# A change to a kernel

A Trainium2 kernel in Tile. Each change is traced through the code before it is run; then its result is given, and at the end why.

## The inputs

From the reference program:

~~~python
kernel_name = 'mk_conv_attn_hybrid_d2_conv_nchw256_7828d5'
~~~

The reference program's inputs, by name, type and shape:

~~~text
x: float32 [8, 256, 32, 32]
L0_conv_w_qkv: float32 [256, 1536]
L0_conv_b_qkv: float32 [1536]
L0_conv_w_out: float32 [512, 256]
L0_conv_b_out: float32 [256]
L1_attn_W: float32 [256, 256]
L1_ffn_router_w: float32 [8, 256]
L1_ffn_w1: float32 [8, 256, 256]
L1_ffn_b1: float32 [8, 256]
L1_ffn_w2: float32 [8, 256, 256]
L1_ffn_b2: float32 [8, 256]
~~~

## The kernel

This version passes the check below.

~~~python
from contextlib import ExitStack, nullcontext
import concourse.bass as bass
import concourse.tile as tile
from concourse import mybir
from concourse.bass import ts
from concourse.masks import make_identity
from concourse._compat import with_exitstack
from concourse.ap import dram_disjoint_views
F32 = mybir.dt.float32
I32 = mybir.dt.int32
AF = mybir.ActivationFunctionType
ALU = mybir.AluOpType
AX = mybir.AxisListType
@with_exitstack
def kernel_body(
    ctx: ExitStack,
    tc: tile.TileContext,
    x: bass.AP,
    w_qkv: bass.AP,
    b_qkv: bass.AP,
    w_out: bass.AP,
    b_out: bass.AP,
    W: bass.AP,
    router_w: bass.AP,
    w1: bass.AP,
    b1: bass.AP,
    w2: bass.AP,
    b2: bass.AP,
    out: bass.AP,
):
    nc = tc.nc
    P = 128
    B, C, S = x.shape
    E, D, FF = w1.shape
    INNER = w_out.shape[0]
    DK = 64
    SCALE = DK ** (-0.5)
    NCC = C // P
    NT = S // P
    NH2 = S // 512
    NPAIR = INNER // P
    NFC = FF // P
    GROUPS = [list(range(B - 1))]
    R = 2
    BR = R * P
    WROW = NCC * FF + NFC * D + NFC + D
    NWB = 3
    NXB = NWB + 1
    dram = ctx.enter_context(tc.tile_pool(name="dram", bufs=1, space=bass.MemoryType.DRAM))
    const = ctx.enter_context(tc.tile_pool(name="const", bufs=1))
    one = ctx.enter_context(tc.tile_pool(name="one", bufs=1))
    two = ctx.enter_context(tc.tile_pool(name="two", bufs=2))
    four = ctx.enter_context(tc.tile_pool(name="four", bufs=4))
    expp = ctx.enter_context(tc.tile_pool(name="expp", bufs=6))
    small = ctx.enter_context(tc.tile_pool(name="small", bufs=6))
    rowp = ctx.enter_context(tc.tile_pool(name="rowp", bufs=3))
    keep = ctx.enter_context(tc.tile_pool(name="keep", bufs=8))
    ps_big = ctx.enter_context(tc.tile_pool(name="ps_big", bufs=3, space=bass.MemoryType.PSUM))
    ps_acc = ctx.enter_context(tc.tile_pool(name="ps_acc", bufs=2, space=bass.MemoryType.PSUM))
    def big(name):
        return ps_big.tile([P, 1024], F32, tag="big", name=name)
    def acc(name):
        return ps_acc.tile([P, 512], F32, tag="acc", name=name)
    scrap = const.tile([P, 512], F32, name="scrap")
    nc.vector.memset(scrap, 0.0)
    ps = acc("ps_idle")
    for _ in range(3):
        nc.tensor.matmul(ps, scrap[:, :P], scrap, start=True, stop=True)
    def load_x(b):
        xT = two.tile([P, NCC, S], F32, tag="xT", name=f"xT_{b}")
        nc.sync.dma_start(xT, x[b].rearrange("(cc p) s -> p cc s", p=P))
        return xT
    wqkv = const.tile([P, NCC, 3, INNER], F32, name="wqkv")
    w_raw = one.tile([P, NCC, 3 * INNER], F32, tag="res", name="w_raw")
    next_x = two.tile([P, NCC, S], F32, tag="xT", name="xT_0")
    for cc in range(NCC):
        nc.sync.dma_start(next_x[:, cc, :], x[0, ts(cc, P), :])
        nc.sync.dma_start(w_raw[:, cc, :], w_qkv[ts(cc, P), :])
    for t in (2, 0, 1):
        for cc in range(NCC):
            copy = nc.scalar.copy if cc == 0 else nc.vector.tensor_copy
            copy(
                wqkv[:, cc, t, :].rearrange("p (h d) -> p h d", d=DK),
                w_raw[:, cc, :].rearrange("p (h t d) -> p h t d", t=3, d=DK)[:, :, t, :],
            )
    b_src = b_qkv.rearrange("(h t d) -> t h d", t=3, d=DK)
    b_rows = two.tile([NPAIR, 2, P], F32, tag="xb", name="b_rows")
    for t in range(2):
        nc.sync.dma_start(
            b_rows[:, t, :].rearrange("g (h d) -> g h d", d=DK),
            b_src[t].rearrange("(g h) d -> g h d", h=2),
        )
    b_v = const.tile([P, INNER], F32, name="b_v")
    nc.sync.dma_start(
        b_v.rearrange("p (h d) -> p h d", d=DK), b_src[2].partition_broadcast(P)
    )
    wo = const.tile([P, NPAIR, C], F32, name="wo")
    nc.sync.dma_start(wo, w_out.rearrange("(g p) c -> p g c", p=P))
    b_o = const.tile([P, C], F32, name="b_o")
    nc.sync.dma_start(b_o, b_out.partition_broadcast(P))
    W_rows = two.tile([P, NCC, D], F32, tag="tr", name="W_rows")
    nc.gpsimd.dma_start(W_rows, W.rearrange("(ec p) d -> p ec d", p=P))
    r_rows = two.tile([E, D], F32, tag="hb", name="r_rows")
    nc.gpsimd.dma_start(r_rows, router_w)
    b1_rows = four.tile([E * NFC, P], F32, tag="vs", name="b1_rows")
    nc.gpsimd.dma_start(b1_rows, b1.rearrange("e (fc p) -> (e fc) p", p=P))
    ident = const.tile([P, P], F32, name="ident")
    make_identity(nc, ident)
    rank = const.tile([P, NT, E], F32, name="rank")
    for e in range(E):
        nc.gpsimd.memset(rank[:, :, e : e + 1], float(E - e))
    e_iota = const.tile([P, E], F32, name="e_iota")
    nc.gpsimd.iota(
        e_iota, [[1, E]], base=0, channel_multiplier=0, allow_small_or_imprecise_dtypes=True
    )
    NBMAX = max(2 * len(g) * S // BR + E - 1 for g in GROUPS)
    b_iota = const.tile([P, NBMAX], F32, name="b_iota")
    nc.gpsimd.iota(
        b_iota, [[1, NBMAX]], base=0, channel_multiplier=0, allow_small_or_imprecise_dtypes=True
    )
    p_iota = const.tile([P, 1], F32, name="p_iota")
    nc.gpsimd.iota(
        p_iota, [[1, 1]], base=0, channel_multiplier=1, allow_small_or_imprecise_dtypes=True
    )
    r_iota = const.tile([P, 1], F32, name="r_iota")
    nc.gpsimd.iota(
        r_iota, [[1, 1]], base=0, channel_multiplier=R, allow_small_or_imprecise_dtypes=True
    )
    ones = const.tile([P, P], F32, name="ones")
    nc.gpsimd.memset(ones, 1.0)
    before = const.tile([P, P], F32, name="before")
    nc.gpsimd.affine_select(
        before,
        ones,
        pattern=[[1, P]],
        base=0,
        channel_multiplier=-1,
        compare_op=ALU.is_gt,
        fill=0.0,
    )
    later = const.tile([P, E, NT], F32, name="later")
    nc.gpsimd.memset(later, 1.0)
    nc.gpsimd.memset(later[:, :, 0:1], 0.0)
    wpack = dram.tile([E * P, WROW], F32, name="wpack")
    wbs = [const.tile([P, WROW], F32, name=f"wb_{i}") for i in range(NWB)]
    ps = acc("ps_bqk")
    for t in range(2):
        nc.tensor.transpose(ps[:, ts(t, NPAIR)], b_rows[:, t, :], ident[:NPAIR, :NPAIR])
    b_qk = const.tile([P, 2, NPAIR], F32, name="b_qk")
    nc.vector.tensor_copy(b_qk.rearrange("p t g -> p (t g)"), ps[:, : 2 * NPAIR])
    b_qks = const.tile([P, 2, NPAIR], F32, name="b_qks")
    nc.vector.tensor_scalar_mul(b_qks[:, 0, :], b_qk[:, 0, :], SCALE)
    nc.vector.tensor_copy(b_qks[:, 1, :], b_qk[:, 1, :])
    ps = acc("ps_W")
    for ec in range(NCC):
        for dc in range(NCC):
            nc.tensor.transpose(
                ps[:, dc * D + ec * P : dc * D + (ec + 1) * P], W_rows[:, ec, ts(dc, P)], ident
            )
    WT = const.tile([P, NCC, D], F32, name="WT")
    nc.vector.tensor_copy(WT.rearrange("p dc e -> p (dc e)"), ps)
    ps = acc("ps_r")
    for dc in range(NCC):
        nc.tensor.transpose(ps[:, ts(dc, E)], r_rows[:, ts(dc, P)], ident[:E, :E])
    NG, GC = 4, P // 4
    rT = const.tile([P, NCC, GC], F32, name="rT")
    nc.vector.memset(rT, 0.0)
    nc.vector.tensor_copy(rT[:, :, :E], ps[:, : NCC * E].rearrange("p (dc e) -> p dc e", e=E))
    ps = acc("ps_b1")
    nc.tensor.transpose(ps[:, : E * NFC], b1_rows, ident[: E * NFC, : E * NFC])
    b1T = const.tile([P, E * NFC], F32, name="b1T")
    nc.vector.tensor_copy(b1T, ps[:, : E * NFC])
    def bcast(t, n):
        return t.unsqueeze(2).to_broadcast([P, NT, n])
    def layer_norm(t, dst, eps, name):
        mv = small.tile([P, NT, 2], F32, tag="mv", name=f"mv_{name}")
        for i in range(NT):
            st = small.tile([P, nc.vector.BN_STATS_DIM], F32, tag="st", name=f"st_{name}_{i}")
            nc.vector.bn_stats(st, t[:, i, :])
            nc.vector.bn_aggr(mv[:, i, :], st)
        rstd = small.tile([P, NT], F32, tag="rstd", name=f"rstd_{name}")
        nc.vector.tensor_scalar_add(rstd, mv[:, :, 1], eps)
        nc.scalar.activation(rstd, rstd, AF.Sqrt)
        nc.vector.reciprocal(rstd, rstd)
        for i in range(NT):
            nc.vector.tensor_scalar(
                dst[:, i, :], t[:, i, :], mv[:, i, 0:1], rstd[:, i : i + 1], ALU.subtract, ALU.mult
            )
    def to_channels(t, dst, name):
        for cc in range(NCC):
            pt = big(f"pt_{name}_{cc}")
            for i in range(NT):
                nc.tensor.transpose(pt[:, ts(i, P)], t[:, i, ts(cc, P)], ident)
            nc.vector.tensor_copy(dst[:, cc, :], pt)
    def prepare():
        zero = wbs[0][:, : 2 * D]
        with tc.issue_after(evicted[0, 0, 1].ins):
            nc.vector.memset(zero, 0.0)
        def fill(group):
            per = E * group.cap // (2 * P)
            return [
                nc.sync.dma_start(
                    group.rows.rearrange("(p c r) d -> p c (r d)", p=P, r=2)[:, c : c + 32],
                    zero.unsqueeze(1).to_broadcast([P, 32, 2 * D]),
                )
                for c in range(0, per, 32)
            ]
        first = fill(groups[0])[0]
        with tc.issue_after(first.ins):
            pack()
    def pack():
        wp = wpack.rearrange("(e p) c -> e p c", p=P)
        for dc in range(NCC):
            nc.sync.dma_start(
                wp[:, :, ts(dc, FF)], w1.rearrange("e (dc p) f -> dc e p f", p=P)[dc]
            )
        at = NCC * FF
        for fc in range(NFC):
            nc.sync.dma_start(
                wp[:, :, at + fc * D : at + (fc + 1) * D],
                w2.rearrange("e (fc p) d -> fc e p d", p=P)[fc],
            )
        at += NFC * D
        nc.sync.dma_start(
            wpack.rearrange("(e p) c -> p e c", p=P)[:, :, at : at + NFC],
            b1T.rearrange("p (e fc) -> p e fc", fc=NFC),
        )
        at += NFC
        for e in range(E):
            nc.sync.dma_start(wp[e, :, at : at + D], b2[e].partition_broadcast(P))
    evicted = {}
    def evict(dst, pq, g, t, scalar):
        scale = SCALE if t == 0 else 1.0
        if scalar:
            return nc.scalar.activation(
                dst, pq, AF.Identity, bias=b_qks[:, t, g : g + 1], scale=scale
            )
        return nc.vector.tensor_scalar(
            dst, pq, b_qk[:, t, g : g + 1], scale, ALU.add, ALU.mult
        )
    def project(b, xT, g, t, scalar=False):
        pq = big(f"pqk_{b}_{g}_{t}")
        dst = two.tile([P, S], F32, tag=f"qk{t}", name=f"qk{t}_{b}_{g}")
        for n in range(NH2):
            for cc in range(NCC):
                mm = nc.tensor.matmul(
                    pq[:, ts(n, 512)],
                    wqkv[:, cc, t, ts(g, P)],
                    xT[:, cc, ts(n, 512)],
                    start=(cc == 0),
                    stop=(cc == NCC - 1),
                )
                if n > 0:
                    tc.declare_no_dep(mm.ins, evicted[b, g, t].ins, reason="the other bank")
            evicted[b, g, t] = evict(dst[:, ts(n, 512)], pq[:, ts(n, 512)], g, t, scalar)
        return dst
    class Begin:
        def __init__(self, b, xT):
            self.b, self.xT = b, xT
            self.v = None
            self.qks = [[]]
            self.todo = list(range(NT))
        def values(self, n, single=False):
            b = self.b
            if self.v is None:
                self.v = one.tile([P, NT, INNER], F32, tag="v", name=f"v_{b}")
            now, self.todo = self.todo[:n], self.todo[n:]
            if single:
                pvs = [acc(f"pv_{b}_{i}") for i in now]
            else:
                pv = big(f"pv_{b}_{now[0]}")
                pvs = [pv[:, ts(at, 512)] for at in range(n)]
            for i, pv in zip(now, pvs):
                for cc in range(NCC):
                    nc.tensor.matmul(
                        pv,
                        self.xT[:, cc, ts(i, P)],
                        wqkv[:, cc, 2, :],
                        start=(cc == 0),
                        stop=(cc == NCC - 1),
                    )
            for i, pv in zip(now, pvs):
                nc.vector.tensor_add(self.v[:, i, :], pv, b_v)
        def project(self, scalar):
            t = len(self.qks[0])
            self.qks[0].append(project(self.b, self.xT, 0, t, scalar))
        def at(self, place):
            if place == "norm 1" or place == "norm 2":
                self.project(True)
            self.values(1)
        def all(self):
            for _ in range(3):
                self.values(2)
            for _ in range(2):
                self.project(False)
        def rest(self):
            assert len(self.todo) == 2
            self.values(2, single=True)
    def nothing(_):
        pass
    def layer0(b, xT, begun, routing):
        v, qks = begun.v, begun.qks
        array = None
        res = one.tile([P, NPAIR, S], F32, tag="res", name=f"res_{b}")
        steps = [(g, j) for g in range(NPAIR) for j in range(NT)]
        LAG = 2
        seconds = {}
        pss, firsts, nmaxes, exps, sums, vss = {}, {}, {}, {}, {}, {}
        po = None
        def score(at, h, n):
            g, j = steps[at]
            q, k = qks[g]
            if n == 0:
                pss[at, h] = big(f"psc_{b}_{g}_{j}_{h}")
            r = slice(h * DK, (h + 1) * DK)
            mm = nc.tensor.matmul(
                pss[at, h][:, ts(n, 512)], k[r, ts(j, P)], q[r, ts(n, 512)], start=True, stop=True
            )
            if n == 1:
                tc.declare_no_dep(mm.ins, firsts.pop((at, h)).ins, reason="the other bank")
        def first_max(at, h):
            g, j = steps[at]
            nmax = small.tile([P, 1], F32, tag="nmax1", name=f"nmax1_{b}_{g}_{j}_{h}")
            firsts[at, h] = nc.vector.tensor_reduce(
                nmax, pss[at, h][:, ts(0, 512)], AX.X, ALU.max, negate=True
            )
            nmaxes[at, h] = nmax
        def soften(at, h):
            g, j = steps[at]
            ps = pss.pop((at, h))
            if h == 0:
                sums[at] = small.tile([P, 2], F32, tag="sums", name=f"sums_{b}_{g}_{j}")
            nmax = small.tile([P, 1], F32, tag="nmax", name=f"nmax_{b}_{g}_{j}_{h}")
            seconds[h] = nc.vector.tensor_scalar(
                scrap,
                ps[:, ts(1, 512)],
                -1.0,
                nmaxes.pop((at, h)),
                ALU.mult,
                ALU.min,
                accum_out=nmax,
            )
            ex = expp.tile([P, 1024], F32, tag="exps", name=f"ex_{b}_{g}_{j}_{h}")
            nc.scalar.activation(
                ex, ps, AF.Exp, bias=nmax, scale=1.0, accum_out=sums[at][:, h : h + 1]
            )
            exps[at, h] = ex
            if h == 1:
                rs = small.tile([P, 2], F32, tag="rs", name=f"rs_{b}_{g}_{j}")
                nc.vector.reciprocal(rs, sums.pop(at))
                vs = four.tile([P, 2, DK], F32, tag="vs", name=f"vs_{b}_{g}_{j}")
                nc.vector.tensor_mul(
                    vs,
                    v[:, j, ts(g, P)].rearrange("p (h d) -> p h d", d=DK),
                    rs.unsqueeze(2).to_broadcast([P, 2, DK]),
                )
                vss[at] = vs
        def gather_values(at):
            nonlocal po
            g, j = steps[at]
            if j == 0:
                po = [acc(f"po_{b}_{g}_{n}") for n in range(NH2)]
            vs = vss.pop(at)
            exs = [exps.pop((at, h)) for h in range(2)]
            for n in range(NH2):
                for h in range(2):
                    mm = nc.tensor.matmul(
                        po[n][h * DK : (h + 1) * DK, :],
                        vs[:, h, :],
                        exs[h][:, ts(n, 512)],
                        start=(j == 0),
                        stop=(j == NT - 1),
                    )
            if j == NT - 1:
                for n in range(NH2):
                    nc.scalar.copy(res[:, g, ts(n, 512)], po[n])
            return mm
        last = len(steps) - 1
        for at in range(last + LAG + 1):
            if at <= last:
                score(at, 0, 0)
            if 0 < at <= last + 1:
                score(at - 1, 1, 1)
                soften(at - 1, 1)
            if at <= last:
                with tc.issue_after(seconds[1].ins) if 1 in seconds else nullcontext():
                    first_max(at, 0)
                score(at, 0, 1)
                score(at, 1, 0)
                soften(at, 0)
                with tc.issue_after(seconds[0].ins):
                    first_max(at, 1)
            if at == 0:
                begun.rest()
                next(routing, None)
            if at >= LAG:
                array = gather_values(at - LAG)
            if at <= last:
                g, j = steps[at]
                if g + 1 < NPAIR and j in (3, 5):
                    if j == 3:
                        qks.append([])
                    qks[g + 1].append(project(b, xT, g + 1, len(qks[g + 1])))
                if array is not None:
                    with tc.issue_after(firsts[at, 1].ins), tc.issue_after(array.ins):
                        next(routing, None)
        for _ in routing:
            pass
        t1 = one.tile([P, NT, C], F32, tag="t1", name=f"t1_{b}")
        n = 1024 // C
        for i in range(0, NT, n):
            pt = big(f"pt_x_{b}_{i}")
            for j in range(n):
                for cc in range(NCC):
                    nc.tensor.transpose(
                        pt[:, j * C + cc * P : j * C + (cc + 1) * P], xT[:, cc, ts(i + j, P)], ident
                    )
            nc.vector.tensor_add(
                t1[:, i : i + n, :],
                pt.rearrange("p (j c) -> p j c", c=C),
                b_o.unsqueeze(1).to_broadcast([P, n, C]),
            )
        for i in range(NT):
            pr = acc(f"pr_{b}_{i}")
            for g in range(NPAIR):
                nc.tensor.matmul(
                    pr[:, :C], res[:, g, ts(i, P)], wo[:, g, :], start=(g == 0), stop=(g == NPAIR - 1)
                )
            nc.vector.tensor_add(t1[:, i, :], pr[:, :C], t1[:, i, :])
        return t1
    def attend(b, t1, fill, step=nothing):
        n1 = one.tile([P, NT, D], F32, tag="n", name=f"n1_{b}")
        layer_norm(t1, n1, 1e-5, f"a{b}")
        fill("norm 1")
        nT = one.tile([P, NCC, S], F32, tag="nT", name=f"nT_{b}")
        to_channels(n1, nT, f"n1_{b}")
        fill("normed 1")
        xa = one.tile([P, NCC, S], F32, tag="xa", name=f"xa_{b}")
        for ec in range(NCC):
            px = big(f"px_{b}_{ec}")
            for dc in range(NCC):
                for n in range(NH2):
                    nc.tensor.matmul(
                        px[:, ts(n, 512)],
                        WT[:, dc, ts(ec, P)],
                        nT[:, dc, ts(n, 512)],
                        start=(dc == 0),
                        stop=(dc == NCC - 1),
                    )
            nc.vector.tensor_copy(xa[:, ec, :], px)
        t2 = t1
        def scores(i):
            psc = big(f"ps1_{b}_{i}")
            for ec in range(NCC):
                for n in range(NH2):
                    nc.tensor.matmul(
                        psc[:, ts(n, 512)],
                        xa[:, ec, ts(i, P)],
                        nT[:, ec, ts(n, 512)],
                        start=(ec == 0),
                        stop=(ec == NCC - 1),
                    )
            nmax = small.tile([P, 1], F32, tag="nmax", name=f"nmax_{b}_{i}")
            nc.vector.tensor_reduce(nmax, psc, AX.X, ALU.max, negate=True)
            ex = expp.tile([P, 1024], F32, tag="exps", name=f"ex1_{b}_{i}")
            ssum = small.tile([P, 1], F32, tag="ssum", name=f"ssum_{b}_{i}")
            nc.scalar.activation(ex, psc, AF.Exp, bias=nmax, scale=1.0, accum_out=ssum)
            return ex, ssum
        def mix(i, ex, ssum):
            if i == NT - 1:
                fill("last weights")
            pt = big(f"pa_{b}_{i}")
            for m in range(NT):
                nc.tensor.transpose(pt[:, ts(m, P)], ex[:, ts(m, P)], ident)
            aT = two.tile([P, S], F32, tag="tr", name=f"aT_{b}_{i}")
            nc.vector.tensor_copy(aT, pt)
            if i == NT - 1:
                fill("last products")
            py = acc(f"py_{b}_{i}")
            for m in range(NT):
                nc.tensor.matmul(
                    py[:, :D], aT[:, ts(m, P)], n1[:, m, :], start=(m == 0), stop=(m == NT - 1)
                )
            rs = small.tile([P, 1], F32, tag="rs1", name=f"rs1_{b}_{i}")
            nc.vector.reciprocal(rs, ssum)
            mixed = nc.vector.scalar_tensor_tensor(
                t2[:, i, :], py[:, :D], rs, t1[:, i, :], ALU.mult, ALU.add
            )
            with tc.issue_after(mixed.ins):
                step(i)
        pending = None
        for i in range(NT):
            now = (i, *scores(i))
            if pending is not None:
                mix(*pending)
            pending = now
        mix(*pending)
        return t2
    def logits(b, nT):
        pl = acc(f"pl_{b}")
        n = S // NG
        for dc in range(NCC):
            for g in range(NG):
                nc.tensor.matmul(
                    pl[ts(g, GC), :n],
                    rT[:, dc, :],
                    nT[:, dc, ts(g, n)],
                    start=(dc == 0),
                    stop=(dc == NCC - 1),
                )
        lT = two.tile([P, n], F32, tag="hb", name=f"lT_{b}")
        nc.scalar.copy(lT, pl[:, :n])
        return lT
    def gates(b, lT):
        def tmp(tag):
            return small.tile([P, NT, E], F32, tag=tag, name=f"{tag}_{b}", bufs=1)
        def col(tag):
            return small.tile([P, NT], F32, tag=tag, name=f"{tag}_{b}", bufs=1)
        n = S // NG
        pt = acc(f"plT_{b}")
        for j in range(n // P):
            nc.tensor.transpose(pt[:, ts(j, P)], lT[:, ts(j, P)], ident)
        l = tmp("g_l")
        nc.vector.tensor_copy(
            l.rearrange("p (g j) e -> p j g e", g=NG),
            pt[:, :n].rearrange("p (j g e) -> p j g e", g=NG, e=GC)[:, :, :, :E],
        )
        yield
        m = col("g_m")
        nc.vector.tensor_reduce(m, l, AX.X, ALU.max)
        p = tmp("g_p")
        nc.vector.tensor_sub(p, l, bcast(m, E))
        nc.scalar.activation(p, p, AF.Exp)
        yield
        z = col("g_z")
        nc.vector.tensor_reduce(z, p, AX.X, ALU.add)
        nc.vector.reciprocal(z, z)
        nc.vector.tensor_mul(p, p, bcast(z, E))
        yield
        def first_of_max(src, tag):
            top, best = col(f"{tag}_top"), col(f"{tag}_best")
            hot = tmp(f"{tag}_hot")
            nc.vector.tensor_reduce(top, src, AX.X, ALU.max)
            nc.vector.tensor_tensor(hot, src, bcast(top, E), ALU.is_equal)
            yield
            nc.vector.tensor_mul(hot, hot, rank)
            nc.vector.tensor_reduce(best, hot, AX.X, ALU.max)
            nc.vector.tensor_tensor(hot, hot, bcast(best, E), ALU.is_equal)
            return top, hot
        top1, hot1 = yield from first_of_max(p, "g_1")
        yield
        rest = tmp("g_rest")
        nc.vector.scalar_tensor_tensor(rest, hot1, -2.0, p, ALU.mult, ALU.add)
        top2, hot2 = yield from first_of_max(rest, "g_2")
        yield
        total = col("g_total")
        nc.vector.tensor_add(total, top1, top2)
        nc.vector.tensor_scalar_max(total, total, 1e-12)
        nc.vector.reciprocal(total, total)
        gate = keep.tile([P, 2, NT], F32, tag="gate", name=f"gate_{b}")
        nc.vector.tensor_mul(gate[:, 0], top1, total)
        nc.vector.tensor_mul(gate[:, 1], top2, total)
        return gate, (hot1, hot2)
    class Group:
        def __init__(self, n, items):
            self.n, self.items = n, items
            self.cap = len(items) * S
            self.nb = 2 * self.cap // BR + E - 1
            self.rows = dram.tile([E * self.cap, D], F32, name=f"rows_{n}")
            self.views = dram_disjoint_views(self.rows, 2 * NT * len(items))
            self.y = dram.tile([self.nb * BR, D], F32, name=f"y_{n}")
            self.sums = [dram.tile([P, NT, D], F32, name=f"sums_{b}") for b in items]
            self.counts = None
            self.kept = {}
    groups = [Group(n, items) for n, items in enumerate(GROUPS)]
    def normed(b, t2, fill):
        n2 = one.tile([P, NT, D], F32, tag="n", name=f"n2_{b}")
        layer_norm(t2, n2, 1e-5, f"f{b}")
        fill("norm 2")
        nT = one.tile([P, NCC, S], F32, tag="nT", name=f"n2T_{b}")
        to_channels(n2, nT, f"n2_{b}")
        nc.gpsimd.tensor_add(t2, t2, n2)
        fill("normed 2")
        l = logits(b, nT)
        return n2, nT, l
    def dispatch(b, n2, l, group):
        gate, hots = yield from gates(b, l)
        yield
        def tmp(tag):
            return small.tile([P, NT, E], F32, tag=tag, name=f"{tag}_{b}", bufs=1)
        both = tmp("d_both")
        nc.vector.tensor_add(both, hots[0], hots[1])
        yield
        yield
        pcn = big(f"pcn_{b}")
        flat = both.rearrange("p i e -> p (i e)")
        nc.tensor.matmul(pcn[:, : NT * E], before, flat, start=True, stop=True)
        nc.tensor.matmul(pcn[:, NT * E : 2 * NT * E], ones, flat, start=True, stop=True)
        cn = small.tile([P, 2, NT, E], F32, tag="d_cn", name=f"d_cn_{b}", bufs=1)
        nc.vector.tensor_copy(cn.rearrange("p t i e -> p (t i e)"), pcn[:, : 2 * NT * E])
        yield
        per = small.tile([P, E, NT], F32, tag="d_per", name=f"d_per_{b}", bufs=1)
        nc.vector.tensor_copy(per, cn[:, 1].rearrange("p i e -> p e i"))
        upto = small.tile([P, E, NT], F32, tag="d_upto", name=f"d_upto_{b}", bufs=1)
        nc.vector.tensor_tensor_scan(
            upto.rearrange("p e i -> p (e i)"),
            later.rearrange("p e i -> p (e i)"),
            per.rearrange("p e i -> p (e i)"),
            0.0,
            ALU.mult,
            ALU.add,
        )
        yield
        rows = tmp("d_rows")
        nc.vector.tensor_sub(rows.rearrange("p i e -> p e i"), upto, per)
        nc.vector.tensor_add(rows, rows, cn[:, 0])
        counts = keep.tile([P, E], F32, tag="counts", name=f"counts_{b}")
        if group.counts is None:
            nc.vector.tensor_copy(counts, upto[:, :, NT - 1])
        else:
            nc.vector.tensor_add(
                rows, rows, group.counts.unsqueeze(1).to_broadcast([P, NT, E])
            )
            nc.vector.tensor_add(counts, group.counts, upto[:, :, NT - 1])
        group.counts = counts
        kept = []
        for k in range(2):
            yield
            hot = hots[k]
            sel = tmp("d_sel")
            nc.vector.tensor_mul(sel, hot, rows)
            row = keep.tile([P, NT], F32, tag=f"row{k}", name=f"row{k}_{b}")
            nc.vector.tensor_reduce(row, sel, AX.X, ALU.add)
            nc.vector.tensor_mul(sel, hot, e_iota.unsqueeze(1).to_broadcast([P, NT, E]))
            exp = keep.tile([P, NT], F32, tag=f"exp{k}", name=f"exp{k}_{b}")
            nc.vector.tensor_reduce(exp, sel, AX.X, ALU.add)
            yield
            to = small.tile([P, NT], F32, tag="d_to", name=f"d_to_{b}_{k}", bufs=2)
            nc.vector.scalar_tensor_tensor(to, exp, float(group.cap), row, ALU.mult, ALU.add)
            at = small.tile([P, NT], I32, tag="d_at", name=f"d_at_{b}_{k}", bufs=2)
            nc.vector.tensor_copy(at, to)
            kept.append((row, exp, at))
        for i in range(NT):
            for k in range(2):
                at = kept[k][2]
                view = group.views[2 * (NT * group.items.index(b) + i) + k]
                nc.gpsimd.indirect_dma_start(
                    out=view[:, :],
                    out_offset=bass.IndirectOffsetOnAxis(ap=at[:, i : i + 1], axis=0),
                    in_=n2[:, i, :],
                    in_offset=None,
                )
        group.kept[b] = gate, [(row, exp) for row, exp, _ in kept]
    def plan(group):
        with tc.issue_after(evicted[B - 1, NPAIR - 1, 1].ins):
            return plan_blocks(group)
    def plan_blocks(group):
        n, nb, cap = group.n, group.nb, group.cap
        counts = group.counts
        steps = cap // BR
        def tmp(tag, shape, dtype=F32):
            return small.tile([P, *shape], dtype, tag=tag, name=f"{tag}_{n}", bufs=1)
        below = tmp("p_below", [E, steps])
        edge = tmp("p_edge", [steps])
        nc.vector.tensor_scalar_mul(edge, b_iota[:, :steps], float(BR))
        nc.vector.tensor_tensor(
            below,
            counts.unsqueeze(2).to_broadcast([P, E, steps]),
            edge.unsqueeze(1).to_broadcast([P, E, steps]),
            ALU.is_gt,
        )
        blocks = tmp("p_blocks", [E])
        nc.vector.tensor_reduce(blocks, below, AX.X, ALU.add)
        ends = tmp("p_ends", [E])
        nc.vector.tensor_tensor_scan(ends, ones[:, :E], blocks, 0.0, ALU.mult, ALU.add)
        first = keep.tile([P, E], F32, tag="first", name=f"first_{n}", bufs=2)
        nc.vector.tensor_sub(first, ends, blocks)
        mine = tmp("p_mine", [nb, E])
        of = b_iota[:, :nb].unsqueeze(2).to_broadcast([P, nb, E])
        nc.vector.tensor_tensor(
            mine, of, ends.unsqueeze(1).to_broadcast([P, nb, E]), ALU.is_ge
        )
        e_of = tmp("p_e", [nb])
        nc.vector.tensor_reduce(e_of, mine, AX.X, ALU.add)
        nc.vector.tensor_scalar_min(e_of, e_of, float(E - 1))
        nc.vector.tensor_tensor(
            mine,
            e_of.unsqueeze(2).to_broadcast([P, nb, E]),
            e_iota.unsqueeze(1).to_broadcast([P, nb, E]),
            ALU.is_equal,
        )
        base = tmp("p_base", [E])
        nc.vector.tensor_scalar(base, first, -float(BR), r_iota, ALU.mult, ALU.add)
        work = tmp("p_work", [nb, E])
        lo, hi = tmp("p_lo", [nb]), tmp("p_hi", [nb])
        nc.vector.tensor_mul(work, mine, base.unsqueeze(1).to_broadcast([P, nb, E]))
        nc.vector.tensor_reduce(lo, work, AX.X, ALU.add)
        nc.vector.scalar_tensor_tensor(lo, b_iota[:, :nb], float(BR), lo, ALU.mult, ALU.add)
        nc.vector.tensor_scalar_min(lo, lo, float(cap - R))
        nc.vector.scalar_tensor_tensor(lo, e_of, float(cap), lo, ALU.mult, ALU.add)
        row_at = keep.tile([P, NBMAX], I32, tag="row_at", name=f"row_at_{n}", bufs=2)
        nc.vector.tensor_copy(row_at[:, :nb], lo)
        nc.vector.tensor_scalar(hi, e_of, float(P), p_iota, ALU.mult, ALU.add)
        same = tmp("p_same", [nb])
        nc.vector.tensor_tensor(
            same[:, NXB:], e_of[:, NXB:], e_of[:, : nb - NXB], ALU.is_equal
        )
        nc.vector.scalar_tensor_tensor(
            hi[:, NXB:], same[:, NXB:], float(E * P), hi[:, NXB:], ALU.mult, ALU.add
        )
        w_at = keep.tile([P, NBMAX], I32, tag="w_at", name=f"w_at_{n}", bufs=2)
        nc.vector.tensor_copy(w_at[:, :nb], hi)
        group.first = first
        return row_at, w_at
    def places(group):
        first = group.first
        for b in group.items:
            gate, kept = group.kept[b]
            ats = []
            for k, (row, exp) in enumerate(kept):
                hot = small.tile([P, NT, E], F32, tag="d_sel", name=f"p_hot_{b}_{k}", bufs=1)
                nc.vector.tensor_tensor(
                    hot,
                    exp.unsqueeze(2).to_broadcast([P, NT, E]),
                    e_iota.unsqueeze(1).to_broadcast([P, NT, E]),
                    ALU.is_equal,
                )
                nc.vector.tensor_mul(
                    hot, hot, first.unsqueeze(1).to_broadcast([P, NT, E])
                )
                to = small.tile([P, NT], F32, tag="d_to", name=f"p_to_{b}_{k}", bufs=2)
                nc.vector.tensor_reduce(to, hot, AX.X, ALU.add)
                nc.vector.scalar_tensor_tensor(to, to, float(BR), row, ALU.mult, ALU.add)
                at = keep.tile([P, NT], I32, tag=f"yat{k}", name=f"yat{k}_{b}")
                nc.vector.tensor_copy(at, to)
                ats.append(at)
            group.kept[b] = gate, ats
    def experts(group):
        n = group.n
        row_at, w_at = plan(group)
        wbs_x = [*wbs, one.tile([P, WROW], F32, tag="v", name="wb_x")]
        def fetch(b):
            wb = wbs_x[b % NXB]
            nc.gpsimd.indirect_dma_start(
                out=wb[:, :],
                out_offset=None,
                in_=wpack[:, :],
                in_offset=bass.IndirectOffsetOnAxis(ap=w_at[:, b : b + 1], axis=0),
                bounds_check=E * P - 1,
                oob_is_err=False,
            )
            xr = rowp.tile([P, R, D], F32, tag="xr", name=f"xr_{n}_{b}")
            nc.gpsimd.indirect_dma_start(
                out=xr.rearrange("p r d -> p (r d)"),
                out_offset=None,
                in_=group.rows[:, :],
                in_offset=bass.IndirectOffsetOnAxis(ap=row_at[:, b : b + 1], axis=0),
            )
            px = big(f"px_{n}_{b}")
            for dc in range(NCC):
                for r in range(R):
                    nc.tensor.transpose(px[:, ts(dc * R + r, P)], xr[:, r, ts(dc, P)], ident)
            xb = two.tile([P, NCC, BR], F32, tag="xb", name=f"xb_{n}_{b}")
            nc.vector.tensor_copy(xb.rearrange("p c t -> p (c t)"), px[:, : NCC * BR])
            return xb
        def hidden(b, xb):
            wb = wbs_x[b % NXB]
            ph = big(f"ph_{n}_{b}")
            for fc in range(NFC):
                for dc in range(NCC):
                    nc.tensor.matmul(
                        ph[:, ts(fc, BR)],
                        wb[:, dc * FF + fc * P : dc * FF + (fc + 1) * P],
                        xb[:, dc, :],
                        start=(dc == 0),
                        stop=(dc == NCC - 1),
                    )
            hT = two.tile([P, NFC, BR], F32, tag=f"qk{b % 2}", name=f"hb_{n}_{b}")
            at = NCC * FF + NFC * D
            for fc in range(NFC):
                nc.scalar.activation(
                    hT[:, fc, :],
                    ph[:, ts(fc, BR)],
                    AF.Gelu,
                    bias=wb[:, at + fc : at + fc + 1],
                    scale=1.0,
                )
            return hT
        def collect(b, hT):
            wb = wbs_x[b % NXB]
            py = acc(f"pe_{n}_{b}")
            at = NCC * FF
            for r in range(R):
                for fc in range(NFC):
                    nc.tensor.matmul(
                        py[:, ts(r, D)],
                        hT[:, fc, ts(r, P)],
                        wb[:, at + fc * D : at + (fc + 1) * D],
                        start=(fc == 0),
                        stop=(fc == NFC - 1),
                    )
            at += NFC * D + NFC
            yb = two.tile([P, R, D], F32, tag="yb", name=f"yb_{n}_{b}")
            added = nc.vector.tensor_add(
                yb,
                py.rearrange("p (r d) -> p r d", d=D),
                wb[:, at : at + D].unsqueeze(1).to_broadcast([P, R, D]),
            )
            nc.sync.dma_start(group.y[ts(b, BR), :].rearrange("(p r) d -> p r d", r=R), yb)
            if b == NXB:
                with tc.issue_after(added.ins):
                    places(group)
        rows, hiddens = {}, {}
        for b in range(group.nb + 2):
            if b - 1 in rows:
                hiddens[b - 1] = hidden(b - 1, rows.pop(b - 1))
            if b < group.nb:
                rows[b] = fetch(b)
            if b - 2 in hiddens:
                collect(b - 2, hiddens.pop(b - 2))
    class Results:
        def __init__(self, group):
            self.group = group
            self.portions = [(b, half) for b in group.items for half in range(2)]
            self.rows = {}
            self.done = 0
            self.total = None
        def gather(self, at):
            b, half = self.portions[at]
            ats = self.group.kept[b][1]
            yk = two.tile([P, NT // 2, 2, D], F32, tag="xT", name=f"yk_{b}_{half}")
            for i in range(NT // 2):
                for k in range(2):
                    block = half * (NT // 2) + i
                    nc.gpsimd.indirect_dma_start(
                        out=yk[:, i, k, :],
                        out_offset=None,
                        in_=self.group.y[:, :],
                        in_offset=bass.IndirectOffsetOnAxis(
                            ap=ats[k][:, block : block + 1], axis=0
                        ),
                    )
            self.rows[at] = yk
        def begin(self):
            for at in range(2):
                self.gather(at)
        def step(self):
            at = self.done
            self.done += 1
            if at % 2 == 0 and at > 0:
                store(self.portions[at - 1][0], self.total, range(NT))
            if at == len(self.portions):
                return
            b, half = self.portions[at]
            gate = self.group.kept[b][0]
            if half == 0:
                self.total = one.tile(
                    [P, NT, D], F32, tag=("v", "res")[at // 2 % 2], name=f"o_{b}"
                )
                nc.sync.dma_start(self.total, self.group.sums[self.group.items.index(b)])
            yk = self.rows.pop(at)
            for i in range(NT // 2):
                block = half * (NT // 2) + i
                for k in range(2):
                    nc.vector.scalar_tensor_tensor(
                        self.total[:, block, :],
                        yk[:, i, k, :],
                        gate[:, k, block : block + 1],
                        self.total[:, block, :],
                        ALU.mult,
                        ALU.add,
                    )
            if at + 2 < len(self.portions):
                self.gather(at + 2)
    def store(b, total, blocks):
        n = len(blocks)
        for cc in range(NCC):
            pt = big(f"pout_{b}_{blocks[0]}_{cc}")
            for at, i in enumerate(blocks):
                nc.tensor.transpose(pt[:, ts(at, P)], total[:, i, ts(cc, P)], ident)
            oT = two.tile([P, S], F32, tag="qk1", name=f"oT_{b}_{blocks[0]}_{cc}")
            nc.scalar.copy(oT[:, : n * P], pt[:, : n * P])
            nc.sync.dma_start(
                out[b, ts(cc, P), blocks[0] * P : (blocks[0] + n) * P], oT[:, : n * P]
            )
    def dense(b, t2, step):
        def weights(e):
            wb = wbs[e % NWB]
            nc.sync.dma_start(
                wb[:, : NCC * FF].rearrange("p (dc f) -> p dc f", f=FF),
                w1[e].rearrange("(dc p) f -> p dc f", p=P),
            )
            nc.sync.dma_start(
                wb[:, NCC * FF : NCC * FF + NFC * D].rearrange("p (fc d) -> p fc d", d=D),
                w2[e].rearrange("(fc p) d -> p fc d", p=P),
            )
        b2_rows = two.tile([E, D], F32, tag="xb", name="b2_rows")
        nc.sync.dma_start(b2_rows, b2)
        for e in range(NWB):
            weights(e)
        _, nT, l = normed(b, t2, nothing)
        routing = gates(b, l)
        while True:
            try:
                next(routing)
            except StopIteration as end:
                gate, hots = end.value
                break
        all_gates = small.tile([P, NT, E], F32, tag="d_both", name=f"all_gates_{b}", bufs=1)
        second = small.tile([P, NT, E], F32, tag="d_rows", name=f"second_{b}", bufs=1)
        nc.vector.tensor_mul(all_gates, hots[0], bcast(gate[:, 0], E))
        nc.vector.tensor_mul(second, hots[1], bcast(gate[:, 1], E))
        nc.vector.tensor_add(all_gates, all_gates, second)
        def biases():
            pg = big(f"pg_{b}")
            for i in range(NT):
                nc.tensor.transpose(pg[:E, ts(i, P)], all_gates[:, i, :], ident)
            gT = two.tile([E, S], F32, tag="tr", name=f"gT_{b}")
            nc.scalar.copy(gT, pg[:E, :])
            for i in range(0, NT, 2):
                pb = acc(f"pb_{b}_{i}")
                for j in range(2):
                    nc.tensor.matmul(
                        pb[:, ts(j, D)], gT[:, ts(i + j, P)], b2_rows, start=True, stop=True
                    )
                nc.vector.tensor_add(
                    t2[:, i : i + 2, :], t2[:, i : i + 2, :], pb.rearrange("p (j d) -> p j d", d=D)
                )
        def hidden(e, n):
            wb = wbs[e % NWB]
            ph = big(f"pdh_{e}_{n}")
            for fc in range(NFC):
                for dc in range(NCC):
                    nc.tensor.matmul(
                        ph[:, ts(fc, 512)],
                        wb[:, dc * FF + fc * P : dc * FF + (fc + 1) * P],
                        nT[:, dc, ts(n, 512)],
                        start=(dc == 0),
                        stop=(dc == NCC - 1),
                    )
            hT = two.tile([P, NFC, 512], F32, tag="qk0", name=f"dh_{e}_{n}")
            for fc in range(NFC):
                nc.scalar.activation(
                    hT[:, fc, :],
                    ph[:, ts(fc, 512)],
                    AF.Gelu,
                    bias=b1T[:, e * NFC + fc : e * NFC + fc + 1],
                    scale=1.0,
                )
            return hT
        def collect(e, n, hT):
            wb = wbs[e % NWB]
            for i in range(0, NT // NH2, 2):
                py = acc(f"pdy_{e}_{n}_{i}")
                for j in range(2):
                    for fc in range(NFC):
                        nc.tensor.matmul(
                            py[:, ts(j, D)],
                            hT[:, fc, ts(i + j, P)],
                            wb[:, NCC * FF + fc * D : NCC * FF + (fc + 1) * D],
                            start=(fc == 0),
                            stop=(fc == NFC - 1),
                        )
                for j in range(2):
                    block = n * (NT // NH2) + i + j
                    added = nc.vector.scalar_tensor_tensor(
                        t2[:, block, :],
                        py[:, ts(j, D)],
                        all_gates[:, block, e : e + 1],
                        t2[:, block, :],
                        ALU.mult,
                        ALU.add,
                    )
            with tc.issue_after(added.ins):
                step(e * NH2 + n)
            if n == NH2 - 1 and e + NWB < E:
                weights(e + NWB)
            if e == E - 1:
                store(b, t2, range(n * (NT // NH2), (n + 1) * (NT // NH2)))
        pending = None
        for at, (e, n) in enumerate((e, n) for e in range(E) for n in range(NH2)):
            now = (e, n, hidden(e, n))
            if at == 1:
                biases()
            if pending is not None:
                collect(*pending)
            pending = now
        collect(*pending)
    begun = Begin(0, next_x)
    begun.all()
    prepare()
    routing = iter(())
    for b in range(B):
        xT = next_x
        if b + 1 < B:
            next_x = load_x(b + 1)
        t1 = layer0(b, xT, begun, routing)
        if b + 1 < B:
            begun = Begin(b + 1, next_x)
            t2 = attend(b, t1, begun.at)
            n2, _, l = normed(b, t2, begun.at)
            nc.sync.dma_start(groups[0].sums[b], t2)
            routing = dispatch(b, n2, l, groups[0])
            continue
        experts(groups[0])
        others = Results(groups[0])
        others.begin()
        early = {1: 1, 2: 1, 3: 1, 5: 1, 6: 1, 7: 1}
        late = {0: 2, 3: 1, 4: 1, 6: 1, 8: 1, 9: 1, 11: 1, 12: 1}
        def step(where, at):
            for _ in range(where.get(at, 0)):
                others.step()
        t2 = attend(b, t1, nothing, lambda i: step(early, i))
        dense(b, t2, lambda i: step(late, i))
        assert others.done > len(others.portions)
_INS = [
    "x",
    "L0_conv_w_qkv",
    "L0_conv_b_qkv",
    "L0_conv_w_out",
    "L0_conv_b_out",
    "L1_attn_W",
    "L1_ffn_router_w",
    "L1_ffn_w1",
    "L1_ffn_b1",
    "L1_ffn_w2",
    "L1_ffn_b2",
]
def kernel(**inputs):
    import numpy as _np
    import concourse.bacc as _bacc
    from concourse.bass_utils import run_bass_kernel_spmd as _run
    nc = _bacc.Bacc("TRN2", target_bir_lowering=False, num_devices=1)
    shape = inputs["x"].shape
    flat = (shape[0], shape[1], shape[2] * shape[3])
    arrays, args = {}, []
    for name in _INS:
        a = _np.ascontiguousarray(inputs[name])
        if name == "x":
            a = a.reshape(flat)
        arrays[f"in_{name}_dram"] = a
        args.append(
            nc.dram_tensor(
                f"in_{name}_dram", a.shape, mybir.dt.from_np(a.dtype), kind="ExternalInput"
            ).ap()
        )
    args.append(nc.dram_tensor("out_0_dram", flat, F32, kind="ExternalOutput").ap())
    with tile.TileContext(nc) as tc:
        kernel_body(tc, *args)
    r = _run(nc, [arrays], core_ids=[0])
    return r.results[0]["out_0_dram"].reshape(shape)
~~~

## The check

Each version is built for the chip and then run in the instruction-level simulator with its race detector on. The run must end, and the outputs must be finite and agree with the reference within bounds. A version can fail by a data race, a semaphore race, a deadlock, NaN or inf, wrong values, a read of memory that it has not written, or a refusal by the build. The simulator fills memory that was never written with NaN and refuses most reads of bytes that still belong to an earlier tile. Tile gives a tile its slot at its first write; tiles of one tag take their slots in the order in which the code first writes them, while other ready work may be reordered; a deadlock over slots is found when the kernel is built.

## Change 1, to the kernel above

~~~diff
--- before.py
+++ after.py
@@ -313,11 +313,16 @@
             if n == 0:
                 pss[at, h] = big(f"psc_{b}_{g}_{j}_{h}")
             r = slice(h * DK, (h + 1) * DK)
-            mm = nc.tensor.matmul(
-                pss[at, h][:, ts(n, 512)], k[r, ts(j, P)], q[r, ts(n, 512)], start=True, stop=True
-            )
-            if n == 1:
-                tc.declare_no_dep(mm.ins, firsts.pop((at, h)).ins, reason="the other bank")
+            for c in range(2):
+                mm = nc.tensor.matmul(
+                    pss[at, h][ts(c, DK), ts(n, 512)],
+                    k[r, j * P + c * DK : j * P + (c + 1) * DK],
+                    q[r, ts(n, 512)],
+                    start=True,
+                    stop=True,
+                )
+                if n == 1:
+                    tc.declare_no_dep(mm.ins, firsts[at, h].ins, reason="the other bank")
         def first_max(at, h):
             g, j = steps[at]
             nmax = small.tile([P, 1], F32, tag="nmax1", name=f"nmax1_{b}_{g}_{j}_{h}")
@@ -355,22 +360,27 @@
                     rs.unsqueeze(2).to_broadcast([P, 2, DK]),
                 )
                 vss[at] = vs
-        def gather_values(at):
+        def gather_values(at, turn):
             nonlocal po
             g, j = steps[at]
-            if j == 0:
+            if j == 0 and turn == 0:
                 po = [acc(f"po_{b}_{g}_{n}") for n in range(NH2)]
-            vs = vss.pop(at)
-            exs = [exps.pop((at, h)) for h in range(2)]
-            for n in range(NH2):
+            for half in range(2):
+                keys = ts(half, DK)
+                n = (half + turn) % 2
                 for h in range(2):
                     mm = nc.tensor.matmul(
-                        po[n][h * DK : (h + 1) * DK, :],
-                        vs[:, h, :],
-                        exs[h][:, ts(n, 512)],
-                        start=(j == 0),
-                        stop=(j == NT - 1),
-                    )
+                        po[n][ts(h, DK), :],
+                        vss[at][keys, h, :],
+                        exps[at, h][keys, ts(n, 512)],
+                        start=(j == 0 and turn == 0),
+                        stop=(j == NT - 1 and turn == 1),
+                    )
+            if turn == 0:
+                return mm
+            vss.pop(at)
+            for h in range(2):
+                exps.pop((at, h))
             if j == NT - 1:
                 for n in range(NH2):
                     nc.scalar.copy(res[:, g, ts(n, 512)], po[n])
@@ -382,6 +392,8 @@
             if 0 < at <= last + 1:
                 score(at - 1, 1, 1)
                 soften(at - 1, 1)
+            if at >= LAG:
+                gather_values(at - LAG, 0)
             if at <= last:
                 with tc.issue_after(seconds[1].ins) if 1 in seconds else nullcontext():
                     first_max(at, 0)
@@ -394,7 +406,7 @@
                 begun.rest()
                 next(routing, None)
             if at >= LAG:
-                array = gather_values(at - LAG)
+                array = gather_values(at - LAG, 1)
             if at <= last:
                 g, j = steps[at]
                 if g + 1 < NPAIR and j in (3, 5):
~~~

### Trace

1. The hunks in order.
- Hunk 1, `score`: one matmul K=64, M=128, N=512 becomes two with M=64, writing `pss[at, h][ts(c, DK), ts(n, 512)]` (tag "big"). `firsts.pop` becomes `firsts[...]`, and `declare_no_dep` is applied to both.
- Hunk 2, `gather_values(at, turn)`: each K=128 product becomes two K=64 products on `keys` 0:64 and 64:128. Bank `po[n]` with `n = (half + turn) % 2` (tag "acc"). New `start`/`stop`; pops and copies only in turn 1.
- Hunk 3: new call `gather_values(at - LAG, 0)` after `soften(at - 1, 1)`.
- Hunk 4: the old call becomes turn 1.

2. Shapes. `WT` is copied from a whole [P, 512] tile, so NCC·D = 512, and `b_o`/`t1` give C = D = 256, NCC = 2. `pq` is [P, 1024], so S = 1024, NT = 8, NH2 = 2. `pv` is 512 wide against `wqkv[:, cc, 2, :]`, so INNER = 512, NPAIR = 4, 32 steps. PSUM stays 3×2 + 2×1 = 8 banks; no new tile.

3. Hunk 1, values and operands. For j = 0: c = 0 takes key columns 0:64 into partitions 0:64, c = 1 columns 64:128 into partitions 64:128. For j = 7: columns 896:960 and 960:1024. The layout equals the old one. Operands start at partition h·64 (row tile), the output at c·64 (column tile); these are multiples of 32. Does the second `start=True` spoil the first? It clears bits on quadrants 2-3 only, data is untouched, and nothing accumulates here. Both matmuls of one call share `r`, so they are one row tile and two column tiles of one bank, which is allowed. Neighbouring `score` calls with another h write another `pss` tile.

4. Hunk 1, the dropped dependency. `first_max` reads `pss[at, h][:, ts(0, 512)]`; both n = 1 matmuls write `ts(1, 512)`, the other bank. `firsts[at, h]` exists in time: `first_max(at, 0)` precedes `score(at, 0, 1)`, and `first_max(at, 1)` precedes `score(at, 1, 1)` of the next trip. `firsts[at, 1]` used by `issue_after` is still present. This closes.

5. Hunk 2, coverage of the sum, per step (g, j):
- turn 0: half 0 → po[0] (h = 0, 1), keys 0:64; half 1 → po[1] (h = 0, 1), keys 64:128.
- turn 1: half 0 → po[1], keys 0:64; half 1 → po[0], keys 64:128.
Each region po[n][h·64:(h+1)·64] receives both key halves once per j, with `exps[...][keys, ts(n, 512)]` matching n. The sum is complete.

6. Flags. At j = 0, turn 0, the four matmuls hit four distinct (bank, partition half) regions, each with `start=True`; h = 0 covers quadrants 0-1, h = 1 quadrants 2-3, so neither clears the other. All later ones accumulate. At j = 7, turn 1, the four regions each get `stop=True` once. The groups are well formed.

7. Reads before writes? Turn 0 at trip `at` reads `vss[at-2]`, `exps[at-2, h]`. `vss[at-2]` is written in `soften(at-2, 1)` at trip at-1. At trip 2 that is step 0, written in trip 1. At trips 32 and 33 (last + LAG = 33) steps 30 and 31 are served; `soften(31, 1)` runs in trip 32. All are written earlier. The pops happen in turn 1 only, after both uses.

8. Slots. "exps" has 6 buffers; at turn 1 of trip `at` the live ones are (at-2, 0/1), (at-1, 0/1), (at, 0): 5, the last read at the same place as before. "vs": 2 live of 4. "acc": `po` is first written in trip 2, after `begun.rest()` in trip 0. For g = 1, step 8, `po` is first written in turn 0 of trip 10; the old pair is released by the copies in turn 1 of trip 9. Does routing take an "acc" tile in between? `acc(f"plT_{b}")` comes in the first `next(routing, None)` at `at == 0`, with its reading copy before the first `yield`; `dispatch` later uses `big`. Can the earlier matmuls close a cycle? Turn 0 waits on the ScalarE copies of trip 9, which depend only on earlier matmuls. No cycle.

9. Row tiles and banks in `gather_values`. `keys` now sets the operands' start partition, so half 0 is row tile 0 and half 1 is row tile 64; both write the same `po` banks. The Trainium skill, PSUM — Partial Sum Buffer, states that different row tiles cannot write one bank at once, that software must synchronise them, and that doing so raises the collision error. Within a turn the rotation keeps them apart: half 0 and half 1 go to different banks. Across turns: turn 0 writes po[0][0:64] from row tile 0, turn 1 writes po[0][0:64] from row tile 64; po[1] gets the reverse. Tile gives two TensorE instructions queue order only, and no printed line adds a semaphore between them.

10. What stands between the turns on the TensorE queue? For at ≤ 31 the code places `score(at, 0, 1)` and `score(at, 1, 0)` between turn 0 and turn 1, and `score(at+1, 0, 0)` (for at ≤ 30), `score(at, 1, 1)` between turn 1 and the next turn 0. These are plain matmuls; no printed `issue_after` pins them between the turns, and ready work may be reordered.

11. The tail. Trip 32: `at <= last` is false, so turn 0 and turn 1 of step 30 follow each other directly. Trip 33: `0 < at <= last + 1` is false too, so turn 1 of step 30, turn 0 and turn 1 of step 31 are adjacent. Turn 0 ends with half 1 → po[1], h = 0, 1 (row tile 64); turn 1 begins with half 0 → po[1], h = 0 (row tile 0), same partitions 0:64, same 512 columns. Both turns read the same `vss` and `exps` tiles, so turn 1 brings no new wait. The Trainium skill, TensorE: Matmul & The Clock Gate, states that matmuls in different row groups run concurrently, starting nanoseconds apart. Two unordered writes then meet in one bank × quadrant, on every batch item.

12. Weighing. Values, flags, slots and first reads close in steps 3-8, and the operands are legal. The remaining fault is the write of one `po` bank from two row tiles with only queue order between them: possible in the middle trips, and with nothing between them in trips 32 and 33 of item 0. The printed lines do not show whether the builder refuses this form or adds a wait. The forecast is a PSUM bank conflict reported as a data race.

Verdict before the run: it fails with a data race (chance of passing: 33 in 100).

### Result

The version failed with a data race.

~~~text
PsumBankConflict: PSUM bank conflict (core 0): PE WRITE(po_0_0_1_316) and the earlier PE WRITE(po_0_0_1_316) both use PSUM bank 6, partitions 0-31, and nothing orders them: the earlier instruction is PE instruction #57 and engine PE is only synchronized with PE instructions through #50. PSUM collision: two Tensor Engine matmuls from different row tiles (stationary operands at SBUF partitions 64 and 0, tiling mode 64x64) write the same PSUM bank quadrant (partitions 0-63 and 0-63) without ordering. The PE array runs different row tiles of one tiling mode concurrently; on trn2 this is NRT error 1004 (PSUM_COLLISION) at 4 or more fp32 columns per matmul and silently wrong sums at 1-2 columns.
Prior Instruction I-319 :  PE Matmult out=[dt.float32@po_0_0_1_316_set:[[512, 64], [1, 512]]] in=[dt.float32@ex_0_0_0_0_263_set+66048:[[1024, 64], [1, 512]], dt.float32@vs_0_0_0_286_set+8192:[[128, 64], [1, 64]]] start_tensor_calc=True stop_tensor_calc=False tile_size=(64, 64) tile_position=(64, 0) 
Current Instruction I-335 :  PE Matmult out=[dt.float32@po_0_0_1_316_set:[[512, 64], [1, 512]]] in=[dt.float32@ex_0_0_0_0_263_set+512:[[1024, 64], [1, 512]], dt.float32@vs_0_0_0_286_set:[[128, 64], [1, 64]]] start_tensor_calc=False stop_tensor_calc=False tile_size=(64, 64) tile_position=(0, 0) 
~~~

## Trying a fix

Step 9 found it: turn 0's `po_0_0_1` write, PE #57, uses stationary partition 64; turn 1's uses 0; PE is synchronised only through #50. Each region needs both `keys` halves, and eight banks leave no second pair. One row tile per product must therefore contract all 128 keys.

~~~diff
--- before.py
+++ after.py
@@ -366,15 +366,12 @@
             if j == 0 and turn == 0:
                 po = [acc(f"po_{b}_{g}_{n}") for n in range(NH2)]
-            for half in range(2):
-                keys = ts(half, DK)
-                n = (half + turn) % 2
-                for h in range(2):
-                    mm = nc.tensor.matmul(
-                        po[n][ts(h, DK), :],
-                        vss[at][keys, h, :],
-                        exps[at, h][keys, ts(n, 512)],
-                        start=(j == 0 and turn == 0),
-                        stop=(j == NT - 1 and turn == 1),
-                    )
+            for h in range(2):
+                mm = nc.tensor.matmul(
+                    po[turn][ts(h, DK), :],
+                    vss[at][:, h, :],
+                    exps[at, h][:, ts(turn, 512)],
+                    start=(j == 0),
+                    stop=(j == NT - 1),
+                )
             if turn == 0:
                 return mm
~~~

Turn 0 fills only `po[0]`, turn 1 only `po[1]`, and every product contracts 128 keys from partition 0, so no second row tile meets a `po` bank. Each region starts at j = 0 and stops at j = 7. The two turns and the split scores stay. The new risk is that the two "acc" tiles are first written in different turns; no other "acc" write is coded between them. A fault in the split scores could still have been hidden. Chance of passing: 91 in 100.

The patched version passed the check.

The run confirms a cure in the simulator; the patched version was not run on a chip. It gives up the `keys` halves and the bank rotation, and keeps the two turns and the split scores, which no run tested alone. The try says a product "must therefore contract all 128 keys"; the message faults writes "without ordering", so a synchronising wait between the turns is another remedy. No other printed place needs the same mend.

## Why change 1 failed

The rule comes from the message and from the Trainium skill, PSUM — Partial Sum Buffer: different row tiles of one tiling mode may not write one bank × quadrant unsynchronised, and queue order does not count. Before the change, the products into `po` used K = 128, one row tile, so queue order sufficed. Where the writes overlap, a chip is harmed too: at 512 columns both sources give error 1004.

The trace in hindsight. Step 9 decided it: it names po[0] and, as "the reverse", po[1], written from row tiles 64 then 0 with no semaphore between. Step 12 stressed trips 32 and 33; the conflict is reported earlier, in trip 2 at step 0 of item 0, where the `score` matmuls coded between the turns did not order the pair. Step 10 left that open, and the run did not reach step 11's tail. The result settles step 12's doubt: the builder accepted the form and added no wait for this pair.

To carry over. When a matmul is split along K into pieces that fall in different row tiles, or matmuls from different row tiles write one PSUM bank for any other reason, list for each PSUM bank × quadrant the successive writers of one tiling mode and check for a synchronising dependency wherever the row tile changes. Other matmuls of the same tiling mode placed in between did not provide one here.
